# A change to a kernel

A Trainium2 kernel in Tile for eight cores. Each change is traced through the code before it is run; then its result is given, and at the end why.

## The inputs

From the reference program:

~~~python
kernel_name = 'mk_seq_postln_d1_jaxref_r4_8a79c0'
~~~

The reference program's inputs, by name, type and shape, before any split over the cores:

~~~text
L0_attn_hidden_states: bfloat16 [8, 1024, 256]
L0_attn_w_in: bfloat16 [1024, 256]
L0_attn_w_conv: bfloat16 [512, 1, 4]
L0_attn_w_xproj: bfloat16 [96, 512]
L0_attn_w_dt: bfloat16 [512, 64]
L0_attn_b_dt: bfloat16 [512]
L0_attn_A_log: bfloat16 [512, 16]
L0_attn_D: bfloat16 [512]
L0_attn_w_out: bfloat16 [256, 512]
L0_ffn_W_qkv: bfloat16 [256, 768]
L0_ffn_b_qkv: bfloat16 [768]
L0_ffn_W_gate: bfloat16 [256, 8]
L0_ffn_b_gate: bfloat16 [8]
L0_ffn_W_experts: bfloat16 [8, 256, 256]
L0_ffn_b_experts: bfloat16 [8, 256]
~~~

## The kernel

This version passes the check below. Parts that the changes do not touch are left out, as marked.

~~~python
from contextlib import ExitStack
from concourse import mybir
AL = mybir.AluOpType
AF = mybir.ActivationFunctionType
AX = mybir.AxisListType
BF = mybir.dt.bfloat16
F32 = mybir.dt.float32
ET = mybir.EngineType
L = 1024
T = 128
NT = L // T
NS = 16
SAFE = 70.0
EPS = 1e-5
def input_shard_spec():
    return {"L0_attn_hidden_states": (("core_a", "core_b", "hbm"), None, None)}
class Threads:
    def __init__(self):
        self.slot = 0
        self.live = []
    def add(self, gen, prio):
        self.live.append([prio, self.slot, gen])
        self.live.sort(key=lambda t: t[0])
    def run(self, budget):
        for t in list(self.live):
            while budget > 0 and t[1] <= self.slot:
                try:
                    wait, cost = next(t[2])
                except StopIteration:
                    self.live.remove(t)
                    break
                t[1] = self.slot + wait
                budget -= cost
        self.slot += 1
def kernel(tc, ins, outs):
    with tc.manual_schedule(engines={ET.PE, ET.Activation, ET.DVE, ET.Pool}):
        body(tc, ins, outs)
def body(tc, ins, outs):
    nc = tc.nc
    out = outs[0]
    V, S, G, PE = nc.vector, nc.scalar, nc.gpsimd, nc.tensor
# ... lines 42 to 48 left out
    combd = nc.dram_tensor("combd", [NT, 8 * T], BF)
    cdram = nc.dram_tensor("cdram", [NT, NS * T], BF)
    with ExitStack() as st:
# ... lines 52 to 54 left out
        WM = stm.enter_context(tc.sbuf_pool(name="mamba", bufs=2, side="right"))
# ... lines 56 to 60 left out
        def big(name="big"):
            return psA.tile([128, 1024], F32, tag="big", name=name)
        def dbxt(name="dbx"):
            return psB.tile([128, 512], F32, tag="dbx", name=name)
        def yt(name="y"):
            return psC.tile([128, 512], F32, tag="y", name=name)
        def pvt(name="pv"):
            return psC.tile([128, 512], F32, tag="pv", name=name)
        wcb = P0.tile([128, 4, 4], BF, name="wcb")
        nc.sync.dma_start(out=wcb[:], in_=w_conv[:, :, :].rearrange("(b p) o k -> p b (o k)", p=128))
        wi = P0.tile([128, 8, 256], BF, name="wi")
        wiv = w_in[:, :].rearrange("(b p) h -> p b h", p=128)
        nc.scalar.dma_start(out=wi[:, 0:4], in_=wiv[:, 0:4])
        xs = P1.tile([128, 8, 256], BF, name="xs")
        xv = x_in[0].rearrange("(b p) h -> p b h", p=128)
        nc.sync.dma_start(out=xs[:, 0:2], in_=xv[:, 0:2])
        alog = P0.tile([128, 4, 16], BF, name="alog")
        nc.scalar.dma_start(out=alog[:], in_=A_log[:, :].rearrange("(b p) n -> p b n", p=128))
        wx = P0.tile([96, 512], BF, name="wx")
# ... lines 80 to 82 left out
        wdt = P0.tile([128, 4, 64], BF, name="wdt")
        nc.sync.dma_start(out=wdt[:], in_=w_dt[:, :].rearrange("(b p) r -> p b r", p=128))
        bdtb = P0.tile([128, 4], BF, name="bdtb")
        db = P0.tile([128, 4], BF, name="db")
# ... lines 87 to 91 left out
        wo = P0.tile([128, 2, 512], BF, name="wo")
        nc.sync.dma_start(out=wo[:], in_=w_out[:, :].rearrange("(b p) d -> p b d", p=128))
        wq = P0.tile([128, 2, 512], BF, name="wq")
        nc.sync.dma_start(out=wq[:], in_=W_qkv[:, 0:512].rearrange("(b p) d -> p b d", p=128))
        wvg = P1.tile([128, 2, 264], BF, name="wvg")
        bvg = P1.tile([1, 264], BF, name="bvg")
        bqk = P0.tile([128, 8], BF, name="bqk")
        ident = P1.tile([128, 128], BF, name="ident")
        V.memset(ident[:], 1.0)
        G.affine_select(out=ident[:], in_=ident[:], pattern=[[-1, 128]], compare_op=AL.is_equal,
                        fill=0.0, base=0, channel_multiplier=1)
        wqk = P1.tile([128, 2, 2, NS, 32], BF, name="wqk")
        V.memset(wqk[:].rearrange("p a b c d -> p (a b c d)").bitcast(F32), 0.0)
        for _ in range(7):
# ... lines 106 to 108 left out
        xT = P0.tile([128, 2, L + 4], BF, name="xT")
        V.memset(xT[:, :, 0:3], 0.0)
        V.memset(bqk[:], 0.0)
        neghalf = P1.tile([128, 2], F32, name="neghalf")
        V.memset(neghalf[:], -0.5)
        ones1 = P1.tile([1, 128], BF, name="ones1")
# ... lines 115 to 124 left out
        Apos = P1.tile([128, 4, 16], F32, name="Apos")
        S.activation(out=Apos[:], in_=alog[:], func=AF.Exp)
        Ad = WM.tile([128, 4, NS, 128], BF, name="Ad", bufs=1)
        def make_Ad(b):
            G.affine_select(out=Ad[:, b], in_=Apos[:, b, :].unsqueeze(2).to_broadcast([128, NS, 128]),
                            pattern=[[0, NS], [-1, 128]], compare_op=AL.is_equal, fill=0.0, base=0, channel_multiplier=1)
        make_Ad(0)
        dconv = P0.tile([128, 4, 4, 128], BF, name="dconv")
# ... lines 133 to 135 left out
        vaug = P1.tile([128, 8, NS, 32], BF, name="vaug")
        def load_xT(b0, nb):
            ps = big("xTp")
            for hb in range(2):
                for i in range(nb):
                    PE.matmul(out=ps[:, hb * 512 + i * 128: hb * 512 + (i + 1) * 128],
                              lhsT=xs[:, b0 + i, hb * 128:(hb + 1) * 128], rhs=ident[:], start=True, stop=True)
            S.copy(out=xT[:, :, 3 + b0 * 128: 3 + (b0 + nb) * 128],
                   in_=ps[:].rearrange("p (h t) -> p h t", h=2)[:, :, 0:nb * 128])
        load_xT(0, 2)
        wf = P0.tile([128, 4, 2, 4, 128], BF, name="wf")
# ... lines 147 to 156 left out
        wxT = P1.tile([128, 4, 96], BF, name="wxT")
# ... lines 158 to 161 left out
        V.tensor_copy(out=wxT[:].rearrange("p b c -> p (b c)"), in_=ps[:, 0:384])
        wdT = P1.tile([64, 512], BF, name="wdT")
# ... lines 164 to 166 left out
        S.copy(out=wdT[:], in_=ps[0:64, 0:512])
        bdt = P1.tile([128, 4], F32, name="bdt")
        dd = P1.tile([128, 4], F32, name="dd")
        ddiag = P1.tile([128, 4, 128], BF, name="ddiag")
        wr = P0.tile([128, 2, 512], BF, name="wr")
        hs = P1.tile([128, 4, L], BF, name="hs")
        gt = P1.tile([128, 4, L], BF, name="gt")
        delta = P1.tile([128, 4, L], BF, name="delta")
        dtT = P1.tile([80, L], BF, name="dtT")
        Btok = P1.tile([128, NT, NS], F32, name="Btok")
        def silu_a(ps, n):
            th = P0.tile([128, 512], F32, tag="th", name="th", bufs=2)
            S.activation(out=th[:, 0:n], in_=ps, func=AF.Tanh)
            return th
        def silu_b(o, th, ps, n):
            V.scalar_tensor_tensor(out=o, in0=th[:, 0:n], scalar=1.0, in1=ps, op0=AL.add, op1=AL.mult)
        def hs_mm(ps, b, t0, n, lo, hi):
            kh = [(k, hb) for k in range(4) for hb in range(2)]
            for i in range(lo, hi):
                k, hb = kh[i]
                PE.matmul(out=ps[:, 0:n], lhsT=wf[:, b, hb, k, :], rhs=xT[:, hb, t0 + k: t0 + k + n],
                          start=(i == 0), stop=(i == 7))
        def g_mm(ps, b, t0, n):
            for hb in range(2):
                PE.matmul(out=ps[:, 0:n], lhsT=wr[:, hb, b * 128:(b + 1) * 128],
                          rhs=xT[:, hb, t0 + 3: t0 + 3 + n], start=(hb == 0), stop=(hb == 1))
# ... lines 193 to 207 left out
        def pre_d(t0, n, b0):
            ps = big("dtp")
            for i in range(2):
                PE.matmul(out=ps[:, i * 512: i * 512 + n], lhsT=wdT[:, (b0 + i) * 128:(b0 + i + 1) * 128],
                          rhs=dtT[0:64, t0:t0 + n], start=True, stop=True)
            for i in range(2):
                S.activation(out=delta[:, b0 + i, t0:t0 + n], in_=ps[:, i * 512: i * 512 + n], func=AF.Softplus,
                             bias=bdt[:, b0 + i:b0 + i + 1])
# ... lines 216 to 242 left out
                        def pend(b=b, t1=t1, m=m, tg=tg, pg=pg):
                            silu_b(gt[:, b, t1:t1 + m], tg, pg[:, 0:m], m)
# ... lines 245 to 253 left out
        zl = P1.tile([128, 4, NS], F32, name="zl")
        x1 = P1.tile([128, 8, 256], BF, name="x1")
        x1T = P1.tile([128, 2, L], BF, name="x1T")
        qk = P1.tile([128, 8, L], BF, name="qk")
        lg = P1.tile([128, 8, 8], F32, name="lg")
        comb = P1.tile([128, 8, 8], F32, name="comb")
        combb = P1.tile([128, 8, 8], BF, name="combb")
        woT = P1.tile([128, 4, 256], BF, name="woT")
        bqf = P1.tile([128, 8], F32, name="bqf")
        nm = P1.tile([128, 32], F32, name="nm")
        blkf = P1.tile([128, 4], F32, name="blkf")
        blk = P1.tile([128, 4], BF, name="blk")
        flag = P1.tile([1, 1], mybir.dt.int32, name="flag")
        def defer(n, fn):
            def gen():
                yield n, 0
                fn()
            g_ = gen()
            next(g_)
            th_.live.append([-1, th_.slot + n, g_])
            th_.live.sort(key=lambda t: t[0])
# ... lines 275 to 277 left out
        def mprep_gen(j):
            t0 = j * T
            while j not in pre_done:
                yield 1, 0
            cb = WM.tile([128, NS, T], BF, tag="cb", name="cb")
            nc.sync.dma_start(out=cb[:].rearrange("p n t -> p (n t)"),
                              in_=cdram[j].unsqueeze(0).to_broadcast([128, NS * T]))
            Bd = WM.tile([128, NS, 128], BF, tag="Bd", name="Bd")
            G.affine_select(out=Bd[:], in_=Btok[:, j, :].unsqueeze(2).to_broadcast([128, NS, 128]),
                            pattern=[[0, NS], [-1, 128]], compare_op=AL.is_equal, fill=0.0, base=0, channel_multiplier=1)
            u = WM.tile([128, 4, T], BF, tag="u", name="u", bufs=1)
            V.tensor_tensor(out=u[:], in0=delta[:, :, t0:t0 + T], in1=hs[:, :, t0:t0 + T], op=AL.mult)
            uT = WM.tile([128, 512], BF, tag="uT", name="uT")
            chunk[j] = (cb, Bd, uT)
            yield 1, 0
            ps = big("uTp")
            for b in range(4):
                PE.matmul(out=ps[:, b * 128:(b + 1) * 128], lhsT=u[:, b, :], rhs=ident[:], start=True, stop=True)
            S.copy(out=uT[:], in_=ps[:, 0:512])
            chunk_ready.add(j)
            yield 1, 250
        steps = [(j, b) for j in range(NT) for b in range(4)]
        NSTEP = len(steps)
        atile, wtile, ztile, zctile, ytile = {}, {}, {}, {}, {}
        def dA(i, h):
            j, b = steps[i]
            if h == 0:
                atile[i] = WM.tile([128, NS, T], F32, tag="a", name="a", bufs=3)
            ps = big("ad")
            for n in range(8):
                PE.matmul(out=ps[:, n * T:(n + 1) * T], lhsT=Ad[:, b, 8 * h + n, :], rhs=delta[:, b, j * T:(j + 1) * T],
                          start=True, stop=True)
            S.activation(out=atile[i][:, 8 * h:8 * h + 8, :].rearrange("p n t -> p (n t)"), in_=ps[:], func=AF.Exp,
                         scale=-1.0)
        def wmem(i):
            j, b = steps[i]
            a = atile[i]
            if j > 0:
                w = WM.tile([128, NS], BF, tag="w", name="w", bufs=3)
                V.tensor_tensor(out=w[:], in0=a[:, :, 0], in1=zl[:, b, :], op=AL.mult)
                wtile[i] = w
            V.memset(a[:, :, 0:1], 0.0)
        dxt = {}
        def dbx(i, q):
            if i >= NSTEP:
                return
            j, b = steps[i]
            cb, Bd, uT = chunk[j]
            dx = dbxt()
            n0 = 4 * q
            PE.matmul(out=dx[:], lhsT=uT[:, b * 128:(b + 1) * 128],
                      rhs=Bd[:, n0:n0 + 4, :].rearrange("p n t -> p (n t)"), start=True, stop=(j == 0))
            if j > 0:
                PE.matmul(out=dx[:].rearrange("p (n t) -> p n t", n=4)[:, :, 0], lhsT=ident[:],
                          rhs=wtile[i][:, n0:n0 + 4], start=False, stop=True)
            dxt[(i, q)] = dx
        def scan(i, q):
            if q == 0:
                ztile[i] = WM.tile([128, NS, T], BF, tag="z", name="z", bufs=2)
            z, a = ztile[i], atile[i]
            V.tensor_tensor_scan(out=z[:, 4 * q:4 * q + 4, :].rearrange("p n t -> p (n t)"),
                                 data0=a[:, 4 * q:4 * q + 4, :].rearrange("p n t -> p (n t)"),
                                 data1=dxt.pop((i, q))[:], initial=0.0, op0=AL.mult, op1=AL.add)
        def zmul(i, h):
            j, b = steps[i]
            zc = WM.tile([128, 8, T], BF, tag="zc", name="zc", bufs=4)
            G.tensor_tensor(out=zc[:], in0=ztile[i][:, 8 * h:8 * h + 8, :], in1=chunk[j][0][:, 8 * h:8 * h + 8, :], op=AL.mult)
            zctile[(i, h)] = zc
        def ysum(i, h):
            j, b = steps[i]
            if b == 0 and h == 0:
                ytile[j] = yt()
            yp = ytile[j][:, b * T:(b + 1) * T]
            if h == 0:
                PE.matmul(out=yp, lhsT=ddiag[:, b, :], rhs=hs[:, b, j * T:(j + 1) * T], start=True, stop=False)
            zc = zctile.pop((i, h))
            for n in range(8):
                PE.matmul(out=yp, lhsT=ident[:], rhs=zc[:, n, :], start=False, stop=(h == 1 and n == 7))
        def ln_stats(r, tag):
            stt = W2.tile([128, 6], F32, tag="bst" + tag, name="bst")
            mv = W2.tile([128, 2], F32, tag="bmv" + tag, name="bmv")
            rs = W2.tile([128, 1], F32, tag="brs" + tag, name="brs")
            V.bn_stats(out=stt[:], in_=r)
            V.bn_aggr(out=mv[:], in_=stt[:])
            G.tensor_scalar(out=rs[:], in0=mv[:, 1:2], scalar1=EPS, scalar2=1.0, op0=AL.add, op1=AL.mult)
            G.tensor_tensor(out=rs[:], in0=rs[:], in1=neghalf[:, 0:1], op=AL.pow)
            return mv, rs
        posted = set()
        def post_gen(j):
            t0 = j * T
            yg = W2.tile([128, 4, T], BF, tag="yg", name="yg")
            V.tensor_tensor(out=yg[:], in0=ytile[j][:].rearrange("p (b t) -> p b t", b=4), in1=gt[:, :, t0:t0 + T], op=AL.mult)
            yield 1, 0
            po = big("po")
            for b in range(4):
                PE.matmul(out=po[:, 0:256], lhsT=yg[:, b, :], rhs=woT[:, b, :], start=(b == 0), stop=(b == 3))
            yield 1, 430
            r = W2.tile([128, 256], F32, tag="r", name="r")
            V.tensor_tensor(out=r[:], in0=po[:, 0:256], in1=xs[:, j, :], op=AL.add)
            mv, rs = ln_stats(r[:], "a")
            yield 5, 0
            V.tensor_scalar(out=x1[:, j, :], in0=r[:], scalar1=mv[:, 0:1], scalar2=rs[:], op0=AL.subtract, op1=AL.mult)
            yield 1, 0
            ps = big("x1Tp")
            for hb in range(2):
                PE.matmul(out=ps[:, hb * 128: (hb + 1) * 128], lhsT=x1[:, j, hb * 128:(hb + 1) * 128], rhs=ident[:],
                          start=True, stop=True)
            S.copy(out=x1T[:, :, t0:t0 + T], in_=ps[:, 0:256].rearrange("p (h t) -> p h t", h=2))
            yield 2, 150
            for qk_ in range(2):
                ps = big("qkp")
                for g in range(4):
                    for kb in range(2):
                        PE.matmul(out=ps[:, g * T:(g + 1) * T],
                                  lhsT=wqk[:, kb, qk_, 4 * g:4 * g + 4, :].rearrange("p h i -> p (h i)"),
                                  rhs=x1T[:, kb, t0:t0 + T], start=(kb == 0), stop=(kb == 1))
                def addb(ps=ps, qk_=qk_):
                    V.tensor_tensor(out=qk[:, 4 * qk_:4 * qk_ + 4, t0:t0 + T],
                                    in0=ps[:, 0:512].rearrange("p (g t) -> p g t", g=4),
                                    in1=bqf[:, 4 * qk_:4 * qk_ + 4].unsqueeze(2).to_broadcast([128, 4, T]), op=AL.add)
                defer(1, addb)
                yield 1, 430
            ps = big("vp")
            for kb in range(2):
                PE.matmul(out=ps[:, 0:264], lhsT=x1T[:, kb, t0:t0 + T], rhs=wvg[:, kb, :], start=(kb == 0), stop=False)
            PE.matmul(out=ps[:, 0:264], lhsT=ones1[:], rhs=bvg[:], start=False, stop=True)
            S.copy(out=vaug[:, j, :, 0:16], in_=ps[:, 0:256].rearrange("p (h d) -> p h d", h=NS))
            defer(1, lambda: V.tensor_copy(out=lg[:, j, :], in_=ps[:, 256:264]))
            posted.add(j)
            yield 2, 350
            sq = W2.tile([128, 8, T], BF, tag="sq", name="sq", bufs=1)
            G.tensor_tensor(out=sq[:], in0=qk[:, :, t0:t0 + T], in1=qk[:, :, t0:t0 + T], op=AL.mult)
            yield 5, 0
            ps = big("sqn")
            for g in range(8):
                PE.matmul(out=ps[:, 4 * g:4 * g + 4], lhsT=sq[:, g, :], rhs=blk[:], start=True, stop=True)
            yield 1, 100
            if j == 0:
                V.tensor_copy(out=nm[:], in_=ps[:, 0:32])
            else:
                V.tensor_tensor(out=nm[:], in0=nm[:], in1=ps[:, 0:32], op=AL.max)
            if j == NT - 1:
                yield 1, 0
                yield from guard_gen()
        def gate(a, b):
            n = b - a
            sh = [128, n, 8]
            m8 = W2.tile([128, 8, 8], F32, tag="m8", name="m8")[:, 0:n]
            e8 = W2.tile([128, 8, 8], F32, tag="e8", name="e8")[:, 0:n]
            mk = W2.tile([128, 8, 8], F32, tag="mk", name="mk")[:, 0:n]
            s8 = W2.tile([128, 8], F32, tag="s8", name="s8")[:, 0:n]
            for i in range(n):
                V.max(out=m8[:, i, :], in_=lg[:, a + i, :])
            V.tensor_tensor(out=e8, in0=lg[:, a:b, :], in1=m8[:, :, 0:1].to_broadcast(sh), op=AL.subtract)
            S.activation(out=e8, in_=e8, func=AF.Exp)
            yield 2, 0
            V.tensor_reduce(out=s8, in_=e8, op=AL.add, axis=AX.X)
            V.reciprocal(out=s8, in_=s8)
            V.tensor_tensor(out=mk, in0=lg[:, a:b, :], in1=m8[:, :, 1:2].to_broadcast(sh), op=AL.is_ge)
            V.tensor_tensor(out=e8, in0=e8, in1=mk, op=AL.mult)
            V.tensor_tensor(out=comb[:, a:b, :], in0=e8, in1=s8.unsqueeze(2).to_broadcast(sh), op=AL.mult)
            V.tensor_copy(out=combb[:, a:b, :], in_=comb[:, a:b, :])
            yield 1, 0
        acco = None
        late = {}
        pending = []
        adone = {}
        def flush():
            while pending:
                pending.pop(0)()
        def job(g, q0, qn, segs, addn):
            groups, cur, used = [], [], 0
            total = sum(n for _, _, n in segs)
            ng = -(-total // 512)
            size = -(-total // (ng * 128)) * 128
            for kb, qa, n in segs:
                while n:
                    m = min(n, size - used)
                    cur.append((kb, qa, m, used))
                    used += m
                    qa += m
                    n -= m
                    if used == size:
                        groups.append((cur, used))
                        cur, used = [], 0
            if cur:
                groups.append((cur, used))
            lastk, firstk = {}, {}
            for grp, _ in groups:
# ... lines 467 to 471 left out
            for gi, (grp, used) in enumerate(groups):
                if any(kb == 7 for kb, _, _, _ in grp) and 7 not in posted:
                    flush()
                    yield from wait_post(7)
                pts = []
                for pr in range(2):
# ... lines 478 to 488 left out
                    pt = W2.tile([128, 2, 512], BF, tag="pt", name="pt", bufs=6)
# ... lines 490 to 492 left out
                def pvmm(gi=gi, grp=grp, pts=pts):
# ... lines 494 to 509 left out
                    def evac():
                        if addn:
                            V.tensor_tensor(out=late["acco"][:, g, q0:q0 + addn], in0=pv[:, 0:addn],
                                            in1=late["acco"][:, g, q0:q0 + addn], op=AL.add)
                        if qn > addn:
                            V.tensor_copy(out=late["acco"][:, g, q0 + addn:q0 + qn], in_=pv[:, addn:qn])
                    if gi == len(groups) - 1:
                        defer(1, evac)
                pending.append(pvmm)
        def stage_jobs(j):
            t = 128 * j
            for part in range(2):
                for g in range(4):
                    if part == 0 and j >= 4:
                        yield ("A", g, 0, 512, [(j, 0, 512)], 512)
                    elif part == 0 and j == 7:
                        pass
                    elif part == 1:
                        q0 = 512 if j >= 4 else 0
                        segs = ([(j, q0, t - q0)] if t > q0 else []) + [(kb, t, 128) for kb in range(j + 1)]
                        yield ("B", g, q0, t + 128 - q0, segs, t - q0)
        def open_late():
            st0.close()
            P9 = st.enter_context(tc.sbuf_pool(name="late", bufs=1))
            late["acco"] = P9.tile([128, 4, L], F32, name="acco")
            late["wex"] = P9.tile([128, 2, 8, 256], BF, name="wex")
            for kb in range(2):
                nc.sync.dma_start(out=late["wex"][:, kb], in_=W_e[:, kb * 128:(kb + 1) * 128, :].rearrange("e p f -> p e f"))
            late["be"] = P9.tile([8, 256], BF, name="be")
            nc.sync.dma_start(out=late["be"][:], in_=b_e[:, :])
            late["accm"] = P9.tile([128, 8, 256], F32, name="accm")
            late["mine"] = P9.tile([128, 8, 256], BF, name="mine")
        def wait_post(j):
            while j not in posted:
                yield 1, 0
        def master():
            yield from pre_gen(256, 384, [(0, 256), (256, 384)])
            yield from pre_gen(640, 384, [(640, 384)])
            open_late()
            yield from wait_post(1)
            for g in range(4):
                yield from job(g, 0, 256, [(0, 0, 256), (1, 0, 256)], 0)
            for j in range(2, 7):
                if j not in posted:
                    flush()
                yield from wait_post(j)
                for _, g, q0, qn, segs, addn in stage_jobs(j):
                    yield from job(g, q0, qn, segs, addn)
            flush()
            while not guarded:
                yield 1, 0
            yield 2, 0
            fallback()
            for g in range(4):
                yield from job(g, 0, 512, [(7, 0, 512)], 512)
            flush()
            defer(2, lambda: adone.update({0: True}))
            for g in range(4):
                yield from job(g, 512, 384, [(7, 512, 384)], 384)
            flush()
            defer(2, lambda: adone.update({1: True}))
            for g in range(4):
                yield from job(g, 896, 128, [(kb, 896, 128) for kb in range(8)], 0)
            flush()
            defer(2, lambda: adone.update({2: True}))
        guarded = []
        def guard_gen():
            nmb = W2.tile([128, 32], BF, tag="nmb", name="nmb", bufs=1)
            V.tensor_scalar(out=nmb[:], in0=nm[:], scalar1=1.02, scalar2=None, op0=AL.mult)
            yield 1, 0
            ps = big("nmT")
            PE.matmul(out=ps[0:32, 0:128], lhsT=nmb[:], rhs=ident[:], start=True, stop=True)
            yield 1, 0
            m32 = W2.tile([32, 1], BF, tag="m32", name="m32", bufs=1)
            V.tensor_reduce(out=m32[:], in_=ps[0:32, 0:128], op=AL.max, axis=AX.X)
            yield 1, 0
            ps = big("nmR")
            PE.matmul(out=ps[0:1, 0:32], lhsT=m32[:], rhs=ident[0:32, 0:32], start=True, stop=True)
            yield 1, 0
            row = W2.tile([1, 32], F32, tag="row", name="row", bufs=1)
            V.tensor_copy(out=row[:], in_=ps[0:1, 0:32])
            V.tensor_tensor(out=row[:, 0:16], in0=row[:, 0:16], in1=row[:, 16:32], op=AL.mult)
            V.tensor_reduce(out=row[:, 16:17], in_=row[:, 0:16], op=AL.max, axis=AX.X)
            V.tensor_scalar(out=row[:, 17:18], in0=row[:, 16:17], scalar1=16.0 * SAFE * SAFE, scalar2=None, op0=AL.is_le)
            V.tensor_copy(out=flag[:], in_=row[:, 17:18])
            guarded.append(1)
            yield 1, 0
        def fallback():
            safe = nc.values_load(flag[0:1, 0:1], min_val=0, max_val=1)
            with tc.If(safe < 1):
                mz = late["PT"].tile([128, 8, 4, 128], BF, name="mz")
                V.memset(mz[:].rearrange("p a b c -> p (a b c)").bitcast(F32), 0.0)
                for qb in range(8):
                    for g in range(4):
                        for s in range(4):
                            sc = big("msc")
                            for h in range(2):
                                PE.matmul(out=sc[:, h * 512:(h + 1) * 512],
                                          lhsT=qk[32 * s:32 * s + 32, g, qb * 128:(qb + 1) * 128],
                                          rhs=qk[32 * s:32 * s + 32, 4 + g, h * 512:(h + 1) * 512], start=True, stop=True,
                                          tile_position=(32 * s, 0), skip_group_check=True)
                            V.tensor_reduce(out=mz[:, qb, g, 32 * s + 16:32 * s + 17], in_=sc[:], op=AL.max, axis=AX.X)
                for qb in range(8):
                    for g in range(4):
                        ps = big("mT")
                        PE.matmul(out=ps[:, 0:128], lhsT=mz[:, qb, g, :], rhs=ident[:], start=True, stop=True)
                        V.tensor_tensor(out=qk[:, g, qb * 128:(qb + 1) * 128], in0=qk[:, g, qb * 128:(qb + 1) * 128],
                                        in1=ps[:, 0:128], op=AL.subtract)
                for g in range(4):
                    for q0, qn in ((0, 512), (512, 384)):
                        pv = pvt("pv")
                        for kb in range(7):
                            for pr in range(2):
                                sc = big("sc")
                                for h in range(2):
                                    s = 2 * pr + h
                                    PE.matmul(out=sc[:, h * 512:h * 512 + qn],
                                              lhsT=qk[32 * s:32 * s + 32, 4 + g, kb * 128:(kb + 1) * 128],
                                              rhs=qk[32 * s:32 * s + 32, g, q0:q0 + qn], start=True, stop=True,
                                              tile_position=(32 * s, 0), skip_group_check=True)
                                pt = W2.tile([128, 2, 512], BF, tag="pt", name="pt", bufs=6)
                                S.activation(out=pt[:, :, 0:qn], in_=sc[:].rearrange("p (h c) -> p h c", h=2)[:, :, 0:qn],
                                             func=AF.Exp, scale=0.25)
                                for h in range(2):
                                    s = 2 * pr + h
                                    PE.matmul(out=pv[32 * s:32 * s + 32, 0:qn], lhsT=vaug[:, kb, 4 * g + s, :],
                                              rhs=pt[:, h, 0:qn], start=(kb == 0), stop=(kb == 6),
                                              tile_position=(0, 32 * s), skip_group_check=True)
                        V.tensor_copy(out=late["acco"][:, g, q0:q0 + qn], in_=pv[:, 0:qn])
        def weights_gen():
            ps = big("wrp")
            for hb in range(2):
                for b in range(4):
                    PE.matmul(out=ps[:, hb * 512 + b * 128: hb * 512 + (b + 1) * 128],
                              lhsT=wi[:, 4 + b, hb * 128:(hb + 1) * 128], rhs=ident[:], start=True, stop=True)
            S.activation(out=wr[:].rearrange("p h d -> p (h d)"), in_=ps[:], func=AF.Copy, scale=0.5)
            yield 4, 430
            ps = big("wop")
            for b in range(4):
                for i in range(2):
                    PE.matmul(out=ps[:, b * 256 + i * 128: b * 256 + (i + 1) * 128], lhsT=wo[:, i, b * 128:(b + 1) * 128],
                              rhs=ident[:], start=True, stop=True)
            S.copy(out=woT[:].rearrange("p b c -> p (b c)"), in_=ps[:])
            yield 2, 430
            for kb in range(2):
                V.tensor_copy(out=wqk[:, kb, :, :, 0:16], in_=wq[:, kb, :].rearrange("p (a h i) -> p a h i", a=2, h=NS))
            yield 1, 0
            ind = P0.tile([128, 1], F32, name="ind")
            V.tensor_reduce(out=ind[:], in_=ident[:].rearrange("p (s i) -> p i s", s=4)[:, 16, :], op=AL.add, axis=AX.X)
            V.tensor_reduce(out=blkf[:], in_=ident[:].rearrange("p (s i) -> p s i", s=4), op=AL.add, axis=AX.X)
            V.tensor_copy(out=blk[:], in_=blkf[:])
            V.tensor_copy(out=bqf[:], in_=bqk[:])
            V.tensor_scalar(out=bqf[:, 4:8], in0=bqf[:, 4:8], scalar1=ind[:], scalar2=None, op0=AL.add)
            yield 1, 0
# ... lines 664 to 670 left out
            def pend(b=b, th=th, ps=ps):
                silu_b(hs[:, b, 0:256], th, ps[:, 0:256], 256)
        pend()
        V.tensor_copy(out=bdt[:], in_=bdtb[:])
# ... lines 675 to 678 left out
        for _ in mprep_gen(0):
            pass
        dA(0, 0)
        dA(0, 1)
        dA(1, 0)
        dA(1, 1)
        wmem(0)
        dbx(0, 0)
        dbx(0, 1)
        V.tensor_copy(out=dd[:], in_=db[:])
        for b in range(4):
            V.tensor_scalar(out=ddiag[:, b, :], in0=ident[:], scalar1=dd[:, b:b + 1], scalar2=None, op0=AL.mult)
        V.memset(vaug[:].rearrange("p a b c -> p (a b c)").bitcast(F32), 0.0)
        V.memset(vaug[:, :, :, 16:17], 1.0)
        make_Ad(2)
        make_Ad(3)
# ... lines 695 to 698 left out
        for i in range(NSTEP):
            for q in range(4):
                if q in (0, 2) and i + 2 < NSTEP:
                    dA(i + 2, q // 2)
                if q == 1 and i + 1 < NSTEP:
                    wmem(i + 1)
                scan(i, q)
                if q == 1:
                    zmul(i, 0)
                    if i >= 1:
                        ysum(i - 1, 0)
                if q == 3:
                    if steps[i][0] < NT - 1:
                        V.tensor_copy(out=zl[:, steps[i][1], :], in_=ztile[i][:, :, T - 1])
                    zmul(i, 1)
                    if i >= 1:
                        ysum(i - 1, 1)
                        if steps[i][1] == 0:
                            th_.add(post_gen(steps[i][0] - 1), 2)
                if q == 1 and steps[i][1] == 1 and 1 <= steps[i][0] < NT - 1:
                    th_.add(mprep_gen(steps[i][0] + 1), 0)
                th_.run(900 if i < 7 else BUDGET)
                if q == 2 and steps[i][1] == 3 and i + 1 < NSTEP:
                    while steps[i + 1][0] not in chunk_ready:
                        th_.run(BUDGET)
                dbx(*((i, q + 2) if q < 2 else (i + 1, q - 2)))
        stm_tiles = None
        ysum(NSTEP - 1, 0)
        ysum(NSTEP - 1, 1)
        def moe_prep(tb):
            cT = PT.tile([8, 128], BF, tag="cT", name="cT", bufs=2)
            pc = dbxt("combT")
            PE.matmul(out=pc[0:8, 0:128], lhsT=combb[:, tb, :], rhs=ident[:], start=True, stop=True)
            yield 1, 0
            V.tensor_copy(out=cT[:], in_=pc[0:8, 0:128])
            nc.sync.dma_start(out=combd[tb].rearrange("(e t) -> e t", e=8), in_=cT[:])
            cB = PT.tile([128, 8, T], BF, tag="cB", name="cB", bufs=2)
            nc.sync.dma_start(out=cB[:].rearrange("p e t -> p (e t)"), in_=combd[tb].unsqueeze(0).to_broadcast([128, 8 * T]))
            xe = PT.tile([128, 2, 8, T], BF, tag="xe", name="xe", bufs=2)
            for hb in range(2):
                G.tensor_tensor(out=xe[:, hb], in0=cB[:],
                                in1=x1T[:, hb, tb * T:(tb + 1) * T].unsqueeze(1).to_broadcast([128, 8, T]), op=AL.mult)
            mprep[tb] = (cT, xe)
            yield 1, 0
        mprep = {}
        def moe_gen(tb):
            cT, xe = mprep.pop(tb)
            ps = dbxt("moep")
            PE.matmul(out=ps[:, 0:256], lhsT=cT[:], rhs=late["be"][:], start=True, stop=False)
            for i in range(16):
                hb, e = divmod(i, 8)
                PE.matmul(out=ps[:, 0:256], lhsT=xe[:, hb, e, :], rhs=late["wex"][:, hb, e, :], start=False, stop=(i == 15))
                if i % 4 == 3:
                    late["moe"] = True
                    yield 1, 0
            V.tensor_tensor(out=late["accm"][:, tb, :], in0=ps[:, 0:256], in1=x1[:, tb, :], op=AL.add)
        def fin_gen(a, b):
            n = b - a
            ab = PT.tile([128, n, 4, T], BF, name=f"ab{a}")
            r = PT.tile([128, n, 256], F32, name=f"r{a}")
            st6 = PT.tile([128, n, 6], F32, name=f"st{a}")
            mv = PT.tile([128, n, 2], F32, name=f"mv{a}")
            rs = PT.tile([128, n], F32, name=f"rs{a}")
            rc = PT.tile([128, n, NS], F32, name=f"rc{a}")
            for i in range(n):
                V.tensor_copy(out=ab[:, i], in_=late["acco"][:, :, (a + i) * T:(a + i + 1) * T])
            yield 2, 0
            for i in range(n):
                ps = dbxt("ftp")
                for g in range(4):
                    PE.matmul(out=ps[:, g * 128:(g + 1) * 128], lhsT=ab[:, i, g, :], rhs=ident[:], start=True, stop=True)
                yield 1, 0
                pv4 = ps[:].rearrange("p (h c) -> p h c", c=32)
                V.reciprocal(out=rc[:, i], in_=pv4[:, :, 16])
                V.tensor_tensor(out=r[:, i].rearrange("p (h d) -> p h d", d=16), in0=pv4[:, :, 0:16],
                                in1=rc[:, i].unsqueeze(2).to_broadcast([128, NS, 16]), op=AL.mult)
            while moed[0] < b:
                yield 1, 0
            V.tensor_tensor(out=r[:], in0=r[:], in1=late["accm"][:, a:b, :], op=AL.add)
            for i in range(n):
                V.bn_stats(out=st6[:, i], in_=r[:, i])
            for i in range(n):
                V.bn_aggr(out=mv[:, i], in_=st6[:, i])
            G.tensor_scalar(out=rs[:], in0=mv[:, :, 1], scalar1=EPS, scalar2=1.0, op0=AL.add, op1=AL.mult)
            G.tensor_tensor(out=rs[:], in0=rs[:], in1=neghalf[:, 0:1].to_broadcast([128, n]), op=AL.pow)
            yield 2, 0
            for i in range(n):
                V.tensor_scalar(out=late["mine"][:, a + i, :], in0=r[:, i], scalar1=mv[:, i, 0:1], scalar2=rs[:, i:i + 1],
                                op0=AL.subtract, op1=AL.mult)
        moed = [0]
        pieces = [(0, 4), (4, 7), (7, 8)]
        stm.close()
        PT = st.enter_context(tc.sbuf_pool(name="recv", bufs=1, side="right"))
        late["PT"] = PT
        every = [PT.tile([128, 8, (b - a) * 256], BF, name=f"every{q}") for q, (a, b) in enumerate(pieces)]
        with tc.collective(replica_groups=[list(range(8))], shared_outs=[e[:] for e in every], sems=len(pieces)) as cc:
            def send(q):
                a, b = pieces[q]
                cc.remote_dma_broadcast_einops(every[q][:], late["mine"][:, a:b].rearrange("p i c -> p (i c)"),
                                               remote_sem=cc.sems[q], repeat="R p f -> S p R f")
            late["tail"] = True
            def fin_thread():
                for q, (a, b) in enumerate(pieces):
                    while q not in adone:
                        yield 1, 0
                    yield from fin_gen(a, b)
                    send(q)
                    yield 1, 0
            def moe_thread():
                yield from gate(0, 7)
                for tb in range(2):
                    yield from moe_prep(tb)
                yield 4, 0
                for tb in range(NT):
                    yield from moe_gen(tb)
                    moed[0] = tb + 1
                    if tb + 2 == 7:
                        while 7 not in posted:
                            yield 1, 0
                        yield 2, 0
                        yield from gate(7, 8)
                    if tb + 2 < NT:
                        yield from moe_prep(tb + 2)
                    yield 1, 0
            th_.add(post_gen(7), 1)
            th_.add(moe_thread(), 10)
            th_.add(fin_thread(), 11)
            while th_.live:
                late["moe"] = False
                th_.run(1000)
                if not late["moe"] and 2 not in adone:
                    wps = dbxt("warm")
                    for _ in range(1):
                        PE.matmul(out=wps[:], lhsT=ident[:], rhs=wqk[:, 0].rearrange("p a b c -> p (a b c)")[:, 0:512],
                                  start=True, stop=True)
            for q in range(len(pieces)):
                cc.wait_inc(cc.sems[q], 16, acquire=[every[q][:]])
        ov = out[:, :, :].rearrange("r (b p) h -> p r b h", p=128)
        for q, (a, b) in enumerate(pieces):
            for tb in range(a, b):
                nc.sync.dma_start(
                    out=ov[:, :, tb, :], in_=every[q][:, :, (tb - a) * 256:(tb - a + 1) * 256])
BUDGET = 500
~~~

## The check

Each version is built for the chip and then run in the instruction-level simulator with its race detector on. The run must end, and the outputs must be finite and agree with the reference within bounds. A version can fail by a data race, a semaphore race, a deadlock, NaN or inf, wrong values, a read of memory that it has not written, or a refusal by the build. The simulator fills memory that was never written with NaN and refuses most reads of bytes that still belong to an earlier tile. Tile gives a tile its slot at its first write; tiles of one tag take their slots in the order in which the code first writes them, while other ready work may be reordered; a deadlock over slots is found when the kernel is built. The race detector takes semaphore waits and drains, with what follows from them, as order. Queue order serves between TensorE's matmuls and transposes, except in the row-tile case below; on another engine it does not order a compute instruction's write after an earlier compute instruction's read, whatever the distance. It also counts as data races, when nothing orders them, two engines on one PSUM bank and 32-partition quadrant, reads included; two matmuls from different row tiles of one tiling mode into one bank and quadrant; and two Pool instructions in which different Q7 cores both read or both write the same 16 partitions, the cores being counted from each operand's start partition. A wait on an engine's compute instruction covers its earlier compute instructions. Most reads of SBUF or PSUM bytes last written under another tensor's name are refused, padding included.

## Change 1, to the kernel above

~~~diff
--- before.py
+++ after.py
@@ -316,7 +316,8 @@
                 w = WM.tile([128, NS], BF, tag="w", name="w", bufs=3)
                 V.tensor_tensor(out=w[:], in0=a[:, :, 0], in1=zl[:, b, :], op=AL.mult)
                 wtile[i] = w
-            V.memset(a[:, :, 0:1], 0.0)
+        def wzero(i):
+            V.memset(atile[i][:, :, 0:1], 0.0)
         dxt = {}
         def dbx(i, q):
             if i >= NSTEP:
@@ -365,6 +366,7 @@
         posted = set()
         def post_gen(j):
             t0 = j * T
+            yield 1, 0
             yg = W2.tile([128, 4, T], BF, tag="yg", name="yg")
             V.tensor_tensor(out=yg[:], in0=ytile[j][:].rearrange("p (b t) -> p b t", b=4), in1=gt[:, :, t0:t0 + T], op=AL.mult)
             yield 1, 0
@@ -375,7 +377,7 @@
             r = W2.tile([128, 256], F32, tag="r", name="r")
             V.tensor_tensor(out=r[:], in0=po[:, 0:256], in1=xs[:, j, :], op=AL.add)
             mv, rs = ln_stats(r[:], "a")
-            yield 5, 0
+            yield (5 if j < NT - 1 else 2), 0
             V.tensor_scalar(out=x1[:, j, :], in0=r[:], scalar1=mv[:, 0:1], scalar2=rs[:], op0=AL.subtract, op1=AL.mult)
             yield 1, 0
             ps = big("x1Tp")
@@ -406,8 +408,8 @@
             posted.add(j)
             yield 2, 350
             sq = W2.tile([128, 8, T], BF, tag="sq", name="sq", bufs=1)
-            G.tensor_tensor(out=sq[:], in0=qk[:, :, t0:t0 + T], in1=qk[:, :, t0:t0 + T], op=AL.mult)
-            yield 5, 0
+            S.activation(out=sq[:], in_=qk[:, :, t0:t0 + T], func=AF.Square)
+            yield 2, 0
             ps = big("sqn")
             for g in range(8):
                 PE.matmul(out=ps[:, 4 * g:4 * g + 4], lhsT=sq[:, g, :], rhs=blk[:], start=True, stop=True)
@@ -417,7 +419,6 @@
             else:
                 V.tensor_tensor(out=nm[:], in0=nm[:], in1=ps[:, 0:32], op=AL.max)
             if j == NT - 1:
-                yield 1, 0
                 yield from guard_gen()
         def gate(a, b):
             n = b - a
@@ -549,23 +550,29 @@
             yield from wait_post(1)
             for g in range(4):
                 yield from job(g, 0, 256, [(0, 0, 256), (1, 0, 256)], 0)
-            for j in range(2, 7):
+            for j in range(2, 6):
                 if j not in posted:
                     flush()
                 yield from wait_post(j)
                 for _, g, q0, qn, segs, addn in stage_jobs(j):
                     yield from job(g, q0, qn, segs, addn)
-            flush()
-            while not guarded:
-                yield 1, 0
-            yield 2, 0
-            fallback()
+            if 6 not in posted:
+                flush()
+            yield from wait_post(6)
+            for g in range(4):
+                yield from job(g, 0, 512, [(6, 0, 512)], 512)
+            def jobB(g):
+                yield from job(g, 512, 384, [(kb, 768, 128) for kb in range(8)] + [(6, 512, 256), (7, 512, 256)], 256)
+            yield from jobB(0)
+            if 7 not in posted:
+                flush()
+            yield from wait_post(7)
             for g in range(4):
                 yield from job(g, 0, 512, [(7, 0, 512)], 512)
             flush()
             defer(2, lambda: adone.update({0: True}))
-            for g in range(4):
-                yield from job(g, 512, 384, [(7, 512, 384)], 384)
+            for g in range(1, 4):
+                yield from jobB(g)
             flush()
             defer(2, lambda: adone.update({1: True}))
             for g in range(4):
@@ -616,26 +623,28 @@
                         V.tensor_tensor(out=qk[:, g, qb * 128:(qb + 1) * 128], in0=qk[:, g, qb * 128:(qb + 1) * 128],
                                         in1=ps[:, 0:128], op=AL.subtract)
                 for g in range(4):
-                    for q0, qn in ((0, 512), (512, 384)):
+                    for q0 in (0, 512):
                         pv = pvt("pv")
-                        for kb in range(7):
+                        for kb in range(8):
                             for pr in range(2):
                                 sc = big("sc")
                                 for h in range(2):
                                     s = 2 * pr + h
-                                    PE.matmul(out=sc[:, h * 512:h * 512 + qn],
+                                    PE.matmul(out=sc[:, h * 512:(h + 1) * 512],
                                               lhsT=qk[32 * s:32 * s + 32, 4 + g, kb * 128:(kb + 1) * 128],
-                                              rhs=qk[32 * s:32 * s + 32, g, q0:q0 + qn], start=True, stop=True,
+                                              rhs=qk[32 * s:32 * s + 32, g, q0:q0 + 512], start=True, stop=True,
                                               tile_position=(32 * s, 0), skip_group_check=True)
                                 pt = W2.tile([128, 2, 512], BF, tag="pt", name="pt", bufs=6)
-                                S.activation(out=pt[:, :, 0:qn], in_=sc[:].rearrange("p (h c) -> p h c", h=2)[:, :, 0:qn],
-                                             func=AF.Exp, scale=0.25)
+                                S.activation(out=pt[:].rearrange("p h c -> p (h c)"), in_=sc[:], func=AF.Exp, scale=0.25)
                                 for h in range(2):
                                     s = 2 * pr + h
-                                    PE.matmul(out=pv[32 * s:32 * s + 32, 0:qn], lhsT=vaug[:, kb, 4 * g + s, :],
-                                              rhs=pt[:, h, 0:qn], start=(kb == 0), stop=(kb == 6),
+                                    PE.matmul(out=pv[32 * s:32 * s + 32, :], lhsT=vaug[:, kb, 4 * g + s, :],
+                                              rhs=pt[:, h, :], start=(kb == 0), stop=(kb == 7),
                                               tile_position=(0, 32 * s), skip_group_check=True)
-                        V.tensor_copy(out=late["acco"][:, g, q0:q0 + qn], in_=pv[:, 0:qn])
+                        V.tensor_copy(out=late["acco"][:, g, q0:q0 + 512], in_=pv[:])
+                for a, b in groups:
+                    for _ in fin_gen(a, b):
+                        pass
         def weights_gen():
             ps = big("wrp")
             for hb in range(2):
@@ -683,6 +692,7 @@
         dA(1, 0)
         dA(1, 1)
         wmem(0)
+        wzero(0)
         dbx(0, 0)
         dbx(0, 1)
         V.tensor_copy(out=dd[:], in_=db[:])
@@ -702,14 +712,16 @@
                     dA(i + 2, q // 2)
                 if q == 1 and i + 1 < NSTEP:
                     wmem(i + 1)
+                if q == 2 and i + 1 < NSTEP:
+                    wzero(i + 1)
                 scan(i, q)
+                if q == 0 and i >= 1 and steps[i - 1][0] < NT - 1:
+                    V.tensor_copy(out=zl[:, steps[i - 1][1], :], in_=ztile[i - 1][:, :, T - 1])
                 if q == 1:
                     zmul(i, 0)
                     if i >= 1:
                         ysum(i - 1, 0)
                 if q == 3:
-                    if steps[i][0] < NT - 1:
-                        V.tensor_copy(out=zl[:, steps[i][1], :], in_=ztile[i][:, :, T - 1])
                     zmul(i, 1)
                     if i >= 1:
                         ysum(i - 1, 1)
@@ -752,14 +764,14 @@
                     late["moe"] = True
                     yield 1, 0
             V.tensor_tensor(out=late["accm"][:, tb, :], in0=ps[:, 0:256], in1=x1[:, tb, :], op=AL.add)
+        ftiles = {}
         def fin_gen(a, b):
             n = b - a
-            ab = PT.tile([128, n, 4, T], BF, name=f"ab{a}")
-            r = PT.tile([128, n, 256], F32, name=f"r{a}")
-            st6 = PT.tile([128, n, 6], F32, name=f"st{a}")
-            mv = PT.tile([128, n, 2], F32, name=f"mv{a}")
-            rs = PT.tile([128, n], F32, name=f"rs{a}")
-            rc = PT.tile([128, n, NS], F32, name=f"rc{a}")
+            if a not in ftiles:
+                ftiles[a] = (PT.tile([128, n, 4, T], BF, name=f"ab{a}"), PT.tile([128, n, 256], F32, name=f"r{a}"),
+                             PT.tile([128, n, 6], F32, name=f"st{a}"), PT.tile([128, n, 2], F32, name=f"mv{a}"),
+                             PT.tile([128, n], F32, name=f"rs{a}"), PT.tile([128, n, NS], F32, name=f"rc{a}"))
+            ab, r, st6, mv, rs, rc = ftiles[a]
             for i in range(n):
                 V.tensor_copy(out=ab[:, i], in_=late["acco"][:, :, (a + i) * T:(a + i + 1) * T])
             yield 2, 0
@@ -786,7 +798,8 @@
                 V.tensor_scalar(out=late["mine"][:, a + i, :], in0=r[:, i], scalar1=mv[:, i, 0:1], scalar2=rs[:, i:i + 1],
                                 op0=AL.subtract, op1=AL.mult)
         moed = [0]
-        pieces = [(0, 4), (4, 7), (7, 8)]
+        groups = [(0, 4), (4, 7), (7, 8)]
+        pieces = [(0, 2), (2, 4), (4, 6), (6, 8)]
         stm.close()
         PT = st.enter_context(tc.sbuf_pool(name="recv", bufs=1, side="right"))
         late["PT"] = PT
@@ -798,25 +811,24 @@
                                                remote_sem=cc.sems[q], repeat="R p f -> S p R f")
             late["tail"] = True
             def fin_thread():
-                for q, (a, b) in enumerate(pieces):
+                for q, (a, b) in enumerate(groups):
                     while q not in adone:
                         yield 1, 0
                     yield from fin_gen(a, b)
-                    send(q)
                     yield 1, 0
             def moe_thread():
-                yield from gate(0, 7)
+                yield from gate(0, 6)
                 for tb in range(2):
                     yield from moe_prep(tb)
                 yield 4, 0
                 for tb in range(NT):
                     yield from moe_gen(tb)
                     moed[0] = tb + 1
-                    if tb + 2 == 7:
-                        while 7 not in posted:
+                    if tb + 2 in (6, 7):
+                        while tb + 2 not in posted:
                             yield 1, 0
                         yield 2, 0
-                        yield from gate(7, 8)
+                        yield from gate(tb + 2, tb + 3)
                     if tb + 2 < NT:
                         yield from moe_prep(tb + 2)
                     yield 1, 0
@@ -828,9 +840,11 @@
                 th_.run(1000)
                 if not late["moe"] and 2 not in adone:
                     wps = dbxt("warm")
-                    for _ in range(1):
-                        PE.matmul(out=wps[:], lhsT=ident[:], rhs=wqk[:, 0].rearrange("p a b c -> p (a b c)")[:, 0:512],
-                                  start=True, stop=True)
+                    PE.matmul(out=wps[:], lhsT=ident[:], rhs=wqk[:, 0].rearrange("p a b c -> p (a b c)")[:, 0:512],
+                              start=True, stop=True)
+            fallback()
+            for q in range(len(pieces)):
+                send(q)
             for q in range(len(pieces)):
                 cc.wait_inc(cc.sems[q], 16, acquire=[every[q][:]])
         ov = out[:, :, :].rearrange("r (b p) h -> p r b h", p=128)
~~~

### Trace

1. The hunks, in the diff's order.
- `wmem` loses its memset; new `wzero(i)` writes `atile[i][:, :, 0:1]`.
- `post_gen` gains `yield 1, 0`; the wait before `x1` is 2 for j = 7.
- `sq` moves from Pool to ScalarE `Square`, then a 2-slot wait; one yield before `guard_gen` goes.
- `master`: stages 2..5 as before; stages 6 and 7 become A jobs plus `jobB`; the wait on `guarded` and the `fallback()` call leave it.
- `fallback`: 8 key blocks, 512 columns, then `fin_gen` over `groups`.
- Main loop: `wzero` at q == 2, the `zl` copy at q == 0 of the next step.
- `ftiles` caches the `fin_gen` tiles.
- `groups` (3) is split from `pieces` (4 × 2 blocks, 4 semaphores).
- `gate(0, 6)`, then gates for 6 and 7; fallback and sends follow the thread loop.

2. `wzero`. At step i, q = 1, `wmem(i + 1)` reads column 0 of `a` and `zl`; at q = 2 `wzero(i + 1)` clears the column; at step i + 1, q = 0, `scan` reads it. Step 0 has `wmem(0)`, `wzero(0)`, and step 30 prepares 31, so every tile is cleared once. `a` has three buffers; step i's `dA(i + 2)` takes the buffer of i - 1, finished. The read, memset and scan are all VectorE accesses to one Tile tile, so Tile emits the waits. Of what `wmem` and `wzero` write, `dbx(i + 1, 0)` at q = 2 needs only `wtile`, already written. Closed by `if q == 2 and i + 1 < NSTEP`.

3. Does the late `zl` copy miss a reader? `wmem(i + 1)` reads the state of step i - 3, same b. Its copy is now issued at step i - 2, q = 0. For step 4: read at step 3, q = 1; the copy of step 0 is at step 1. For step 31: read at step 30; the copy of step 27 is at step 28, where `steps[27][0]` = 6 < 7. `z` has two buffers, and z of step i + 1 takes the buffer of i - 1 only at step i + 1, after the copy at i. Nothing is lost.

4. The extra first yield in `post_gen`: could a `y` bank be requested before `yg` is issued? The thread is added at step (j+1, 0), q = 3, and uses that run for the bare yield. `yg` comes at (j+1, 1), q = 0. `ysum` asks for `ytile[j+1]` at (j+1, 1), q = 1, before that step's run. So the read precedes even if tag `y` has one buffer. Budget: the previous post thread, 16 slots older, now has offsets yg 1, po 2, r 3, x1 8, x1T 9, qk 11 and 12, vp 13, sq 15, sqn 17, nm 18. At offset 17 it charges 100 of 500, leaving room. `mprep_gen` finished earlier because `chunk_ready` was demanded at b = 3. The left-out thread priorities could only delay it; no printed line spends the slot.

5. `Square`. The operands are SBUF bf16 `[128, 8, 128]`, legal for ScalarE, and the Trainium skill names `Square` among the functions, with a 1-ULP budget. `qk` is written by `addb`, deferred to offsets 12 and 13, before 15. `sq` has one buffer, read at 17, next written at 31. Removing the yield before `guard_gen` leaves two VectorE operations on `nm`, ordered by Tile.

6. Attention coverage. Queries 0..511 receive keys 6 and 7 through A jobs. Queries 512..767 have keys 0..5 from stages 4 and 5: stage 4 gives 512..639 keys 0..4, stage 5 adds key 5 and gives 640..767 keys 0..5. `jobB` adds keys 6 and 7 there, and keys 0..7 for 768..895. The last job handles 896..1023. Each pair occurs once. Evacuation has `addn` = 256: `acco[512:768]` is added to, `acco[768:896]` is copied fresh, so no unwritten `acco` is read.

7. `jobB` groups. The total is 8·128 + 512 = 1536, ng = 3, size = 512. Groups: (0..3 at 768), (4..7 at 768), (6 and 7 at 512, 256 each); no segment splits. Does a start destroy a partial sum? The Trainium skill's PSUM page says `first_mm` clears bits over the whole bank and written quadrants. Here the 768 columns finish through key 7 before key 6 at 512 starts, so data already summed stays and nothing later accumulates onto it. The start tables and `pvmm` are partly left out; `(0, 0, 256), (1, 0, 256)` already presents the same two-key shape, and stage 6 presented one query block across several groups.

8. `jobB(0)` meets key 7 in group 1. With 7 unposted the job flushes and waits. Can a flush that issues job A's last `pvmm` and then `jobB`'s first, before the deferred `evac`, deadlock on one `pv` bank? TensorE would wait for `evac`, issued next slot at priority -1. VectorE operations queued before it read matmuls of earlier slots: `addb`, `accm`, `cT` and `ftp` each follow a yield or defer. None depends on a TensorE instruction behind the blocked one. `post_gen(7)` uses `big` and does not need `pv`. The wait ends by `posted.add(j)`; by then `vaug` is copied and the key half of `qk` was added at the same slot's defers.

9. `adone`. Entry 0 follows all key-7 A jobs and a flush, two slots after, while evac is one slot after. Entry 1 follows `jobB(1..3)`, and `jobB(0)` is earlier. `fin_thread` enumerates three `groups`, matching three entries.

10. Gates. `post_gen(5)` is added at step 24, q = 3 (slot 99 by steps), so its `lg` copy is near slot 113, before the tail at 128: `gate(0, 6)` reads written data. For 6 and 7 the thread waits for `posted`, then two slots, while `lg` is deferred by one. tb = 4 gates 6 before `moe_prep(6)`; tb = 5 gates 7 before `moe_prep(7)`.

11. Fallback placement. The loop runs until `th_.live` is empty, so `guard_gen` has written `flag`, and `moed[0]` = 8 keeps `fin_gen` from yielding forever inside the `If`. Python names: `groups` and `fin_gen` are locals of `body`, bound before the call; the `groups` inside `job` is its own local. `fallback` ran inside the collective before too, since master's call came from the tail loop. `ftiles` reuses tiles under their own names, so no second allocation is made. The `sc`, `pt` and `pv` slices become full width and stay in one bank per 512 columns.

12. Sends. `every` is now 4 × (8·512·2) = 32 KiB per partition; before it was 16 + 12 + 4 = 32 KiB, so no growth. Each piece reads `mine[:, a:b]`; block 6 comes from group (4, 7) and block 7 from (7, 8), both issued before any send. Each piece has its own semaphore, waited to 16 with its own `acquire`. The output copy indexes `(tb - a) * 256`, within 512.

13. Warm-up matmul: only the one-trip loop is removed. Its `dbx` slot and the later `ftp` in the `If` take psB slots in the order in which the code first writes them; warm tiles have no readers to wait for.

14. Weighing: no certain fault was met. The riskiest new access is `jobB`'s accumulation in one `pv` bank with key 7 pending; it is closed by the segment order, which completes the 768 columns before 512 starts, and by the wait on `posted`. The residual risk is in the left-out lines of `job` and in the builder's treatment of `fin_gen` inside the `If`. The forecast is a pass.

Verdict before the run: it passes the check (chance of passing: 80 in 100).

### Result

The version passed the check.

## Why change 1 passed

A near version read memory that it had not written, or went out of bounds:

~~~text
concourse.bass_interp.WorkerFailure: Worker process crashed during simulation: 1 (exit code 1), 2 (exit code 1), 3 (exit code 1), 4 (exit code 1), 5 (exit code 1), 6 (exit code 1), 7 (exit code 1), 8 (exit code 1)
Worker 1 raised RuntimeError: Attempt to read data for sbuf tensor lg_242 (id: 44) accessed memory that's uninitialized
(The other workers' errors are in this exception's `raised`, and on stderr.)
~~~

From that version to this one:

~~~diff
--- before.py
+++ after.py
@@ -818,5 +818,5 @@
                     yield 1, 0
             def moe_thread():
-                yield from gate(0, 7)
+                yield from gate(0, 6)
                 for tb in range(2):
                     yield from moe_prep(tb)
@@ -825,9 +825,9 @@
                     yield from moe_gen(tb)
                     moed[0] = tb + 1
-                    if tb + 2 == 7:
-                        while 7 not in posted:
+                    if tb + 2 in (6, 7):
+                        while tb + 2 not in posted:
                             yield 1, 0
                         yield 2, 0
-                        yield from gate(7, 8)
+                        yield from gate(tb + 2, tb + 3)
                     if tb + 2 < NT:
                         yield from moe_prep(tb + 2)
~~~

The narrow place is block 6's gate column. Numbering the first main-loop run 0, `post_gen(6)` is added at step 28, q = 3, slot 115. The added `yield 1, 0` puts its `vp` stage at slot 128 (115 + 13), and `defer(1, lambda: V.tensor_copy(out=lg[:, j, :], in_=ps[:, 256:264]))` at 129. The tail starts `moe_thread` at slot 128.

The near version still called `gate(0, 7)` there. Its `V.max(out=m8[:, i, :], in_=lg[:, a + i, :])` with i = 6 was issued before anything wrote `lg[:, 6, :]`; no later write can serve that read. The message reports a read of `lg_242` "that's uninitialized". It names neither the column nor the reader; in the printed code only `gate` reads `lg`, and `V.max` is the first instruction there to do so.

In the kernel before the change, `vp` fell at slot 127. The deferred copy ran at 128 with priority -1, ahead of `moe_thread` at 10: a margin of nothing, spent by the new yield.

This version calls `gate(0, 6)`, whose last column is copied at slot 113. Block 6 waits on `while tb + 2 not in posted:` and then `yield 2, 0`, one slot beyond the defer. The deciding rule is the checker's, shown by the message; the order comes from the code.

On a chip. No chip run of this version is shown, and a pass in the simulator leaves that open.

The trace in hindsight. The forecast was right. Step 10 decided it: "its `lg` copy is near slot 113, before the tail at 128", then the posted wait and two slots for blocks 6 and 7. Recounted, 99 + 13 + 1 = 113 holds. It did not carry the count on to block 6 (slot 129), which shows why the gate had to be split, and step 14 ranked `jobB` as the riskiest access instead.

Steps 7 and 8 rested on left-out lines of `job`, `pvmm` and the pool depths. The pass settles those doubts for these inputs in the simulator; whether the `If` arm in `fallback()` executed is not shown.

To carry over. When a yield is added to a cooperative thread, recount the slot of each deferred write against every reader that starts at a fixed slot without testing a posted flag.
